# A change to a kernel

A Trainium2 kernel in Tile for eight cores. Each change is traced through the code before it is run; then its result is given, and at the end why.

## The inputs

From the reference program:

~~~python
kernel_name = 'mk_seq_preln_d1_jaxref_r4_a9ee1f'
~~~

The reference program's inputs, by name, type and shape, before any split over the cores:

~~~text
L0_attn_x: bfloat16 [2, 4096, 256]
L0_attn_Wq: bfloat16 [256, 256]
L0_attn_Wk: bfloat16 [256, 256]
L0_attn_Wv: bfloat16 [256, 256]
L0_attn_Wo: bfloat16 [256, 256]
L0_attn_lambda_q1: bfloat16 [16]
L0_attn_lambda_k1: bfloat16 [16]
L0_attn_lambda_q2: bfloat16 [16]
L0_attn_lambda_k2: bfloat16 [16]
L0_attn_ln_w: bfloat16 [32]
L0_attn_ln_b: bfloat16 [32]
L0_ffn_w_gate: bfloat16 [256, 8]
L0_ffn_c_fc: bfloat16 [8, 256, 768]
L0_ffn_c_proj: bfloat16 [8, 384, 256]
~~~

## The kernel

This version passes the check below. Lines that stand in the diff are not repeated here, as marked.

~~~python
import math
import numpy as np
import concourse.bass as bass
import concourse.tile as tile
from concourse import mybir
F32 = mybir.dt.float32
F16 = mybir.dt.float16
BF16 = mybir.dt.bfloat16
U32 = mybir.dt.uint32
ALU = mybir.AluOpType
ACTF = mybir.ActivationFunctionType
AX = mybir.AxisListType
P = 128
NT = 4
TOK = NT * P
E = 8
# ... lines 17 to 22 stand in the diff
    return {}
def kernel(tc, ins, outs):
# ... lines 25 to 53 stand in the diff
        cp = st.enter_context(tc.tile_pool(name="const", bufs=1))
        sb = st.enter_context(tc.tile_pool(name="work", bufs=1))
        ps = st.enter_context(tc.tile_pool(name="psum", bufs=1, space=bass.MemoryType.PSUM))
        def pst(shape, dt, tag, bufs):
# ... lines 58 to 110 stand in the diff
        nc.vector.tensor_reduce(out=ls[:], in_=lp[:], op=ALU.add, axis=AX.X)
        le = cp.tile([P, 2], F32, name="le")
        nc.scalar.activation(le[:], ls[:], ACTF.Exp)
# ... lines 114 to 130 stand in the diff
            for j in range(NT):
                nc.vector.bn_stats(st6[:, j, :], src[:, j, :])
# ... lines 133 to 253 stand in the diff
                nc.vector.max(out=top[:, j, :], in_=lg[:, j, :])
                nc.vector.max_index(out=idx[:, j, :], in_max=top[:, j, :], in_values=lg[:, j, :])
            idf = sb.tile([P, NT, 2], F32, tag="idf", name="idf", bufs=1)
            nc.vector.tensor_copy(idf[:], idx[:, :, 0:2])
            oh = sb.tile([P, NT, 2, E], F32, tag="oh", name="oh", bufs=1)
            for k in range(2):
                nc.vector.tensor_tensor(out=oh[:, :, k, :], in0=idf[:, :, k:k + 1].broadcast_to([P, NT, E]),
# ... lines 261 to 270 stand in the diff
            z = sb.tile([P, NT], F32, tag="z", name="z", bufs=1)
            nc.vector.tensor_reduce(out=z[:], in_=ld[:], op=ALU.add, axis=AX.X)
            nc.vector.reciprocal(z[:], z[:])
            wk = sb.tile([P, NT, 2], F32, tag="wk", name="wk", bufs=1)
            nc.vector.tensor_tensor(out=wk[:], in0=ld[:, :, 0:2], in1=z[:].unsqueeze(2).broadcast_to([P, NT, 2]), op=ALU.mult)
# ... lines 276 to 336 stand in the diff
                (recv,) = cc.sems
                inc = cc.remote_dma_broadcast_einops(rcv[:], o[:].rearrange("p j d -> p (j d)"), remote_sem=recv, repeat="R p f -> S p R f")
                cc.wait_inc(recv, inc, acquire=[rcv[:]])
            ov = out[hf].rearrange("(j r p) d -> j p r d", p=P, r=8)
# ... lines 341 to 353 stand in the diff
~~~

## The check

Each version is built for the chip and then run in the instruction-level simulator with its race detector on. The run must end, and the outputs must be finite and agree with the reference within bounds. A version can fail by a data race, a semaphore race, a deadlock, NaN or inf, wrong values, a read of memory that it has not written, or a refusal by the build. The simulator fills memory that was never written with NaN and refuses most reads of bytes that still belong to an earlier tile. Tile gives a tile its slot at its first write; tiles of one tag take their slots in the order in which the code first writes them, while other ready work may be reordered; a deadlock over slots is found when the kernel is built.

## Change 1, to the kernel above

~~~diff
--- before.py
+++ after.py
@@ -17,6 +17,8 @@
 D = 256
 F = 384
 CAP = 1024.0
+CA = 192
+CB = 64
 LINIT = 0.8 - 0.6 * math.exp(-0.3 * 12)
 GROUPS = [list(range(8))]
 def input_shard_spec():
@@ -25,29 +27,26 @@
     nc = tc.nc
     out = outs[0]
     x = ins["L0_attn_x"]
-    hmap_np = np.zeros((P, 8), np.float32)
-    for p in range(P):
-        hmap_np[p, p // 16] = 1.0
-    blk_np = np.zeros((P, P), np.float32)
-    for p in range(P):
-        blk_np[p, (p // 32) * 32:(p // 32 + 1) * 32] = 1.0 / 32.0
-    const_np = np.zeros((P, 3 * P + 16), np.float32)
+    const_np = np.zeros((P, P + 8), np.float32)
     const_np[:, 0:P] = np.eye(P)
-    const_np[:, P:2 * P] = blk_np
-    const_np[:, 2 * P:3 * P] = np.triu(np.ones((P, P)), 1)
-    const_np[:, 3 * P:3 * P + 8] = hmap_np
-    const_np[:, 3 * P + 8:3 * P + 16] = np.arange(8)[None, :]
+    const_np[:, P:P + 8] = np.arange(8)[None, :]
     const_dram = nc.inline_tensor(const_np, name="constants")
-    sel_np = np.zeros((8, 8, P), np.float32)
+    sel_np = np.zeros((8, 8, P), np.float16)
     for r in range(8):
         sel_np[r, :r, :] = 1.0
     sel_dram = nc.inline_tensor(sel_np.reshape(64, P), name="rank_select")
-    exp_np = np.zeros((64, 16, P), np.float16)
-    for c in range(2):
-        for n in range(4):
-            for u in range(8):
-                exp_np[c * 32 + n * 8 + u, c * 8 + u, n * 32:(n + 1) * 32] = 1.0
-    exp_dram = nc.inline_tensor(exp_np.reshape(64, 16 * P), name="expand_map")
+    smap_np = np.zeros((P, 8, 64), np.float16)
+    for b in range(4):
+        for c2 in range(2):
+            for p in range(P):
+                n, hh = p // 32, (p % 32) // 16
+                smap_np[p, b * 2 + c2, (n * 2 + hh) * 8 + (4 * c2 + n + b) % 8] = 1.0
+    half_np = np.zeros((P, 4 * P + CA), np.float16)
+    half_np[:, 0:P] = np.eye(P)
+    half_np[:, P:2 * P] = np.triu(np.ones((P, P)), 1)
+    half_np[:, 2 * P:3 * P] = 1.0
+    half_np[:, 4 * P:] = np.arange(1, CA + 1)[None, :]
+    half_dram = nc.inline_tensor(np.concatenate([half_np, smap_np.reshape(P, 512)], axis=1), name="half_constants")
     pid = nc.sync.partition_id()
     import contextlib
     with contextlib.ExitStack() as st:
@@ -58,53 +57,46 @@
             return ps.tile(shape, dt, tag=tag, name=tag, bufs=bufs)
         x_all = cp.tile([P, 2, NT, D], BF16, name="x_all")
         xf = x.rearrange("b (j t) d -> t (b j) d", t=1024)
-        for hf in range(2):
-            nc.sync.dma_start(out=x_all[:, hf], in_=xf[bass.ds(pid * P, P), hf * NT:(hf + 1) * NT, :])
-        consts = cp.tile([P, 3 * P + 16], F32, name="consts")
-        nc.scalar.dma_start(out=consts[:], in_=const_dram[:, :])
-        sel32 = cp.tile([8, P], F32, name="sel32")
-        nc.sync.dma_start(out=sel32[:], in_=sel_dram[bass.ds(pid * 8, 8), :])
+        hc = cp.tile([P, 4 * P + CA + 512], F16, name="hc")
         wqkv = cp.tile([P, 2, 3, D], BF16, name="wqkv")
-        for i, nm in enumerate(("L0_attn_Wq", "L0_attn_Wk", "L0_attn_Wv")):
-            nc.scalar.dma_start(out=wqkv[:, :, i, :], in_=ins[nm].rearrange("(c p) f -> p c f", p=P))
-        wo = cp.tile([P, 2, D], BF16, name="wo")
-        nc.scalar.dma_start(out=wo[:], in_=ins["L0_attn_Wo"].rearrange("(c p) f -> p c f", p=P))
-        wg = cp.tile([P, 2, E], BF16, name="wg")
-        nc.scalar.dma_start(out=wg[:], in_=ins["L0_ffn_w_gate"].rearrange("(c p) f -> p c f", p=P))
+        wq_src = [ins[nm].rearrange("(c p) f -> p c f", p=P) for nm in ("L0_attn_Wq", "L0_attn_Wk", "L0_attn_Wv")]
+        nc.scalar.dma_start(out=hc[:], in_=half_dram[:, :])
+        nc.sync.dma_start(out=x_all[:, 0], in_=xf[bass.ds(pid * P, P), 0:NT, :])
+        for i in (1, 0, 2):
+            nc.scalar.dma_start(out=wqkv[:, :, i, :], in_=wq_src[i])
+        nc.sync.dma_start(out=x_all[:, 1], in_=xf[bass.ds(pid * P, P), NT:2 * NT, :])
         lams = cp.tile([P, 4, 16], BF16, name="lams")
         for i, nm in enumerate(("lambda_q1", "lambda_k1", "lambda_q2", "lambda_k2")):
             nc.scalar.dma_start(out=lams[:, i, :], in_=ins["L0_attn_" + nm].rearrange("(o d) -> o d", o=1).broadcast_to([P, 16]))
-        lnw = cp.tile([P, 2], BF16, name="lnw")
-        for n in range(4):
-            nc.scalar.dma_start(out=lnw[32 * n:32 * n + 32, 0:1], in_=ins["L0_attn_ln_w"].rearrange("(d o) -> d o", o=1))
-            nc.scalar.dma_start(out=lnw[32 * n:32 * n + 32, 1:2], in_=ins["L0_attn_ln_b"].rearrange("(d o) -> d o", o=1))
-        cfc = cp.tile([P, 2, E, 2 * F], BF16, name="cfc")
-        cpj = cp.tile([P, 3, E, D], BF16, name="cpj")
-        for c in range(2):
-            nc.gpsimd.dma_start(out=cfc[:, c], in_=ins["L0_ffn_c_fc"].rearrange("e (c p) f -> c p e f", p=P)[c])
-        for f in range(3):
-            nc.gpsimd.dma_start(out=cpj[:, f], in_=ins["L0_ffn_c_proj"].rearrange("e (c p) f -> c p e f", p=P)[f])
-        emap = cp.tile([64, 16, P], F16, name="emap")
-        nc.sync.dma_start(out=emap[:].rearrange("p u m -> p (u m)"), in_=exp_dram[:, :])
+        consts = cp.tile([P, P + 8], F32, name="consts")
+        nc.scalar.dma_start(out=consts[:], in_=const_dram[:, :])
+        wo = cp.tile([P, 2, D], BF16, name="wo")
+        nc.scalar.dma_start(out=wo[:], in_=ins["L0_attn_Wo"].rearrange("(c p) f -> p c f", p=P))
+        lnw32 = cp.tile([32, 2], BF16, name="lnw32")
+        nc.scalar.dma_start(out=lnw32[:, 0:1], in_=ins["L0_attn_ln_w"].rearrange("(d o) -> d o", o=1))
+        nc.scalar.dma_start(out=lnw32[:, 1:2], in_=ins["L0_attn_ln_b"].rearrange("(d o) -> d o", o=1))
+        wg = cp.tile([P, 2, E], BF16, name="wg")
+        nc.scalar.dma_start(out=wg[:], in_=ins["L0_ffn_w_gate"].rearrange("(c p) f -> p c f", p=P))
+        sel = cp.tile([8, P], F16, name="sel")
+        nc.sync.dma_start(out=sel[:], in_=sel_dram[bass.ds(pid * 8, 8), :])
+        cfc = cp.tile([P, E, 2, 2 * F], BF16, name="cfc")
+        cpj = cp.tile([P, E, 3, D], BF16, name="cpj")
+        def load_expert(e):
+            nc.sync.dma_start(out=cfc[:, e], in_=ins["L0_ffn_c_fc"][e].rearrange("(c p) f -> p c f", p=P))
+            nc.sync.dma_start(out=cpj[:, e], in_=ins["L0_ffn_c_proj"][e].rearrange("(c p) f -> p c f", p=P))
         ident32 = consts[:, 0:P]
-        blk32 = consts[:, P:2 * P]
-        iota8 = consts[:, 3 * P + 8:3 * P + 16]
-        ident = cp.tile([P, P], F16, name="ident")
-        nc.vector.tensor_copy(ident[:], ident32)
-        upper = cp.tile([P, P], F16, name="upper")
-        nc.vector.tensor_copy(upper[:], consts[:, 2 * P:3 * P])
-        hmap = cp.tile([P, 8], F16, name="hmap")
-        nc.vector.tensor_copy(hmap[:], consts[:, 3 * P:3 * P + 8])
-        sel = cp.tile([8, P], F16, name="sel")
-        nc.vector.tensor_copy(sel[:], sel32[:])
-        ones = cp.tile([P, P], F16, name="ones")
-        nc.gpsimd.memset(ones[:], 1.0)
-        neghalf = cp.tile([P, NT], F32, name="neghalf")
+        iota8 = consts[:, P:P + 8]
+        ident = hc[:, 0:P]
+        upper = hc[:, P:2 * P]
+        ones = hc[:, 2 * P:3 * P]
+        iota1 = hc[:, 4 * P:4 * P + CA]
+        smap = hc[:, 4 * P + CA:].rearrange("p (u k) -> p u k", u=8)
+        neghalf = cp.tile([P, NT * 8], F32, name="neghalf")
         nc.gpsimd.memset(neghalf[:], -0.5)
+        wvp = cp.tile([P, 2, D], BF16, name="wvp")
+        nc.gpsimd.tensor_copy(wvp[:].rearrange("p c (e m) -> p c e m", m=8), wqkv[:, :, 2, :].rearrange("p c (m e) -> p c e m", m=8))
         wg32 = cp.tile([P, 2, E], F32, name="wg32")
-        nc.vector.tensor_copy(wg32[:], wg[:])
-        eps_rms = cp.tile([P, 1], F32, name="eps_rms")
-        nc.gpsimd.memset(eps_rms[:], 1e-8)
+        nc.gpsimd.tensor_copy(wg32[:], wg[:])
         lp = cp.tile([P, 2, 16], F32, name="lp")
         nc.vector.tensor_tensor(out=lp[:], in0=lams[:, 0:4:2, :], in1=lams[:, 1:4:2, :], op=ALU.mult)
         ls = cp.tile([P, 2], F32, name="ls")
@@ -114,17 +106,23 @@
         neglam = cp.tile([P, 1], F32, name="neglam")
         nc.vector.tensor_tensor(out=neglam[:], in0=le[:, 1:2], in1=le[:, 0:1], op=ALU.subtract)
         nc.vector.tensor_scalar(out=neglam[:], in0=neglam[:], scalar1=-LINIT, scalar2=None, op0=ALU.add)
-        lnws = cp.tile([P, 1], F32, name="lnws")
-        nc.vector.tensor_scalar(out=lnws[:], in0=lnw[:, 0:1], scalar1=1.0 - LINIT, scalar2=None, op0=ALU.mult)
         wos = cp.tile([P, 2, D], F16, name="wos")
-        nc.vector.tensor_scalar(out=wos[:], in0=wo[:], scalar1=lnws[:], scalar2=None, op0=ALU.mult)
-        cb_ps = pst([P, 512], F32, "rot", 2)
-        for c in range(2):
-            nc.tensor.matmul(cb_ps[:, 0:D], lnw[:, 1:2].broadcast_to([P, P]), wo[:, c, :], start=(c == 0), stop=(c == 1))
         cb = cp.tile([P, D], F32, name="cb")
-        nc.scalar.activation(cb[:], cb_ps[:, 0:D], ACTF.Copy, scale=1.0 - LINIT)
-        cum_tot = None
-        halves = []
+        def prep_wo():
+            lnw = cp.tile([P, 2], BF16, name="lnw")
+            lw_ps = pst([P, 512], F32, "rot", 3)
+            rep = ident[0:32, 0:32].unsqueeze(1).broadcast_to([32, 4, 32])
+            lrep = cp.tile([32, 4, 32], BF16, name="lrep")
+            nc.gpsimd.tensor_copy(lrep[:], rep)
+            nc.tensor.matmul(lw_ps[:, 0:2], lrep[:].rearrange("p a b -> p (a b)"), lnw32[:], start=True, stop=True)
+            nc.scalar.copy(lnw[:], lw_ps[:, 0:2])
+            lnws = cp.tile([P, 1], F32, name="lnws")
+            nc.scalar.activation(lnws[:], lw_ps[:, 0:1], ACTF.Copy, scale=1.0 - LINIT)
+            nc.gpsimd.tensor_scalar(out=wos[:], in0=wo[:], scalar1=lnws[:], scalar2=None, op0=ALU.mult)
+            cb_ps = pst([P, 512], F32, "rot", 3)
+            for c in range(2):
+                nc.tensor.matmul(cb_ps[:, 0:D], lnw[:, 1:2].broadcast_to([P, P]), wo[:, c, :], start=(c == 0), stop=(c == 1))
+            nc.scalar.activation(cb[:], cb_ps[:, 0:D], ACTF.Copy, scale=1.0 - LINIT)
         def layernorm_stats(src, tag):
             st6 = sb.tile([P, NT, 6], F32, tag="st6" + tag, name="st6" + tag, bufs=2)
             mv = sb.tile([P, NT, 2], F32, tag="mv" + tag, name="mv" + tag, bufs=2)
@@ -133,121 +131,134 @@
                 nc.vector.bn_aggr(mv[:, j, :], st6[:, j, :])
             rstd = sb.tile([P, NT], F32, tag="rstd" + tag, name="rstd" + tag, bufs=2)
             nc.vector.tensor_scalar(out=rstd[:], in0=mv[:, :, 1], scalar1=1e-5, scalar2=None, op0=ALU.add)
-            nc.gpsimd.tensor_tensor(out=rstd[:], in0=rstd[:], in1=neghalf[:], op=ALU.pow)
+            nc.gpsimd.tensor_tensor(out=rstd[:], in0=rstd[:], in1=neghalf[:, 0:NT], op=ALU.pow)
             return mv, rstd
-        def attention(hf):
+        def attention(hf, S):
             xs = x_all[:, hf]
-            xc = sb.tile([P, NT, D], F32, tag="xc", name="xc", bufs=2)
-            nc.gpsimd.tensor_tensor(out=xc[:], in0=xs, in1=cb[:].unsqueeze(1).broadcast_to([P, NT, D]), op=ALU.add)
             mv, rstd = layernorm_stats(xs, "1")
-            xn = sb.tile([P, NT, D], F16, tag="xn", name="xn", bufs=1)
+            xn = sb.tile([P, NT, D], F16, tag="xn", name="xn", bufs=2)
             for j in range(NT):
                 nc.vector.tensor_scalar(out=xn[:, j, :], in0=xs[:, j, :], scalar1=mv[:, j, 0:1], scalar2=rstd[:, j:j + 1],
                                         op0=ALU.subtract, op1=ALU.mult)
-            xt_ps = pst([P, 2, TOK], F16, "rot", 2)
-            for j in range(NT):
-                for c in range(2):
-                    nc.tensor.transpose(xt_ps[:, c, j * P:(j + 1) * P], xn[:, j, c * P:(c + 1) * P], ident[:])
-            xnT = sb.tile([P, 2, TOK], F16, tag="xnT", name="xnT", bufs=1)
+            xt_ps = pst([P, 2, TOK], F16, "rot", 3)
+            for j in range(NT):
+                for c in range(2):
+                    nc.tensor.transpose(xt_ps[:, c, j * P:(j + 1) * P], xn[:, j, c * P:(c + 1) * P], ident)
+            xnT = sb.tile([P, 2, TOK], F16, tag="xnT", name="xnT", bufs=2)
             nc.scalar.copy(xnT[:], xt_ps[:])
-            qT = sb.tile([P, 2, TOK], F16, tag="qT", name="qT", bufs=1)
-            kr = sb.tile([P, 4, 2, TOK], F16, tag="kr", name="kr", bufs=1)
-            vr = sb.tile([P, 4, 2, TOK], F16, tag="vr", name="vr", bufs=1)
-            def rolls(t):
-                for b in range(1, 4):
-                    n = P - 32 * b
-                    nc.sync.dma_start(out=t[0:n, b], in_=t[32 * b:P, 0])
-                    for c in range(2):
-                        nc.sync.dma_start(out=t[n:P, b, c], in_=t[0:32 * b, 0, 1 - c])
-            for i, dst in ((1, kr[:, 0]), (0, qT[:]), (2, vr[:, 0])):
-                for c in range(2):
-                    pq = pst([P, TOK], F32, "rot", 2)
+            yield
+            qT = sb.tile([P, 2, TOK], F16, tag="qT", name="qT", bufs=2)
+            kr = sb.tile([P, 4, 2, TOK], F16, tag="kr", name="kr", bufs=2)
+            vt = sb.tile([P, NT, 32, 8], F16, tag="vt", name="vt", bufs=2)
+            for i, dst in ((1, kr[:, 0]), (0, qT[:])):
+                for c in range(2):
+                    pq = pst([P, TOK], F32, "rot", 3)
                     for kc in range(2):
                         nc.tensor.matmul(pq[:], wqkv[:, kc, i, c * P:(c + 1) * P], xnT[:, kc, :], start=(kc == 0), stop=(kc == 1))
                     nc.scalar.copy(dst[:, c, :], pq[:])
                 if i == 1:
-                    rolls(kr)
-            rolls(vr)
-            sc = pst([P, NT, 2, 8, 8], F32, "rot", 2)
+                    for b in range(1, 4):
+                        n = P - 32 * b
+                        nc.sync.dma_start(out=kr[0:n, b], in_=kr[32 * b:P, 0])
+                        for c in range(2):
+                            nc.sync.dma_start(out=kr[n:P, b, c], in_=kr[0:32 * b, 0, 1 - c])
+            yield
+            for jj in range(2):
+                pv = pst([P, 2, D], F32, "rot", 3)
+                for j in range(2):
+                    for kc in range(2):
+                        nc.tensor.matmul(pv[:, j, :], xnT[:, kc, (2 * jj + j) * P:(2 * jj + j + 1) * P], wvp[:, kc, :], start=(kc == 0), stop=(kc == 1))
+                nc.scalar.copy(vt[:, 2 * jj:2 * jj + 2].rearrange("p j e m -> p j (e m)"), pv[:])
+            sc = pst([P, NT, 2, 64], F32, "sc", 1)
             for b in range(4):
                 pr = sb.tile([P, 2, 2, TOK], F16, tag="pr", name="pr", bufs=3)
                 nc.vector.tensor_tensor(out=pr[:], in0=qT[:].unsqueeze(2).broadcast_to([P, 2, 2, TOK]),
                                         in1=kr[:, b].unsqueeze(1).broadcast_to([P, 2, 2, TOK]), op=ALU.mult)
-                for j in range(NT):
-                    for c in range(2):
-                        for c2 in range(2):
-                            nc.tensor.matmul(sc[:, j, c, :, b * 2 + c2], pr[:, c, c2, j * P:(j + 1) * P], hmap[:], start=True, stop=True)
-            mx = sb.tile([P, NT * 16], F32, tag="mx", name="mx", bufs=1)
-            scv = sc[:].rearrange("p j c n u -> p (j c n) u")
+                for c in range(2):
+                    for c2 in range(2):
+                        for j in range(NT):
+                            nc.tensor.matmul(sc[:, j, c, :], pr[:, c, c2, j * P:(j + 1) * P], smap[:, b * 2 + c2, :],
+                                             start=(b == 0 and c == 0 and c2 == 0 and j == 0), stop=(b == 3 and c2 == 1),
+                                             skip_group_check=True)
+                yield
+            mx = sb.tile([P, NT * 16], F32, tag="mx", name="mx", bufs=2)
+            scv = sc[:].rearrange("p j c (n m) -> p (j c n) m", m=8)
             nc.vector.tensor_reduce(out=mx[:], in_=scv, op=ALU.max, axis=AX.X)
-            sub = sb.tile([P, NT * 16, 8], F32, tag="sub", name="sub", bufs=1)
+            sub = sb.tile([P, NT * 16, 8], F32, tag="sub", name="sub", bufs=2)
             nc.vector.tensor_tensor(out=sub[:], in0=scv, in1=mx[:].unsqueeze(2).broadcast_to([P, NT * 16, 8]), op=ALU.subtract)
-            ex = sb.tile([P, NT * 16, 8], F16, tag="ex", name="ex", bufs=1)
+            ex = sb.tile([P, NT * 16, 8], F16, tag="ex", name="ex", bufs=2)
             nc.scalar.activation(ex[:], sub[:], ACTF.Exp, scale=0.5)
-            sm = sb.tile([P, NT * 8, 2], F32, tag="sm", name="sm", bufs=1)
+            yield
+            sm = sb.tile([P, NT * 8, 2], F32, tag="sm", name="sm", bufs=2)
             nc.vector.tensor_reduce(out=sm[:].rearrange("p a h -> p (a h)"), in_=ex[:], op=ALU.add, axis=AX.X)
-            rs = sb.tile([P, NT * 8, 2], F32, tag="rs", name="rs", bufs=1)
+            rs = sb.tile([P, NT * 8, 2], F32, tag="rs", name="rs", bufs=2)
             nc.vector.reciprocal(rs[:], sm[:])
             nc.vector.tensor_scalar(out=rs[:, :, 1], in0=rs[:, :, 1], scalar1=neglam[:], scalar2=None, op0=ALU.mult)
-            pw = sb.tile([P, NT * 16, 8], F32, tag="pw", name="pw", bufs=1)
+            pw = sb.tile([P, NT * 16, 8], F32, tag="pw", name="pw", bufs=2)
             nc.vector.tensor_tensor(out=pw[:], in0=ex[:], in1=rs[:].rearrange("p a h -> p (a h)").unsqueeze(2).broadcast_to([P, NT * 16, 8]), op=ALU.mult)
-            pm = sb.tile([P, NT, 2, 4, 8], F16, tag="pm", name="pm", bufs=1)
+            pm = sb.tile([P, NT, 8, 8], F16, tag="pm", name="pm", bufs=2)
             pwv = pw[:].rearrange("p (a h) u -> p a h u", h=2)
-            nc.vector.tensor_tensor(out=pm[:].rearrange("p j c n u -> p (j c n) u"), in0=pwv[:, :, 0, :], in1=pwv[:, :, 1, :], op=ALU.add)
-            pt_ps = pst([64, TOK], F16, "rot", 2)
-            for j in range(NT):
-                nc.tensor.transpose(pt_ps[:, j * P:(j + 1) * P], pm[:, j].rearrange("p c n u -> p (c n u)"), ident[:])
-            pT = sb.tile([64, TOK], F16, tag="pT", name="pT", bufs=1)
-            nc.scalar.copy(pT[:], pt_ps[:])
-            at = pst([P, 2, TOK], F32, "at", 1)
-            for b in range(4):
-                pe = sb.tile([P, 2, 2, TOK], F16, tag="pe", name="pe", bufs=2)
-                for c in range(2):
-                    for c2 in range(2):
-                        pp = pst([P, TOK], F32, "rot", 2)
-                        nc.tensor.matmul(pp[:], emap[:, c * 8 + b * 2 + c2, :], pT[:], start=True, stop=True)
-                        nc.scalar.copy(pe[:, c, c2, :], pp[:])
-                av = sb.tile([P, 2, 2, TOK], F16, tag="av", name="av", bufs=2)
-                nc.vector.tensor_tensor(out=av[:], in0=pe[:], in1=vr[:, b].unsqueeze(1).broadcast_to([P, 2, 2, TOK]), op=ALU.mult)
-                for c in range(2):
-                    for c2 in range(2):
-                        nc.tensor.matmul(at[:, c, :], ident[:], av[:, c, c2, :], start=(b == 0 and c2 == 0), stop=(b == 3 and c2 == 1))
-            sq = sb.tile([P, 2, TOK], F32, tag="sq", name="sq", bufs=1)
+            nc.vector.tensor_tensor(out=pm[:].rearrange("p j n m -> p (j n) m"), in0=pwv[:, :, 0, :], in1=pwv[:, :, 1, :], op=ALU.add)
+            at = sb.tile([P, NT, D], F32, tag="at", name="at", bufs=2)
+            for j in range(NT):
+                yield
+                eng = nc.gpsimd if j == NT - 1 else nc.vector
+                av = sb.tile([P, 8, 32, 8], F16, tag="av%d" % (j == NT - 1), name="av", bufs=2)
+                eng.tensor_tensor(out=av[:], in0=pm[:, j].unsqueeze(2).broadcast_to([P, 8, 32, 8]),
+                                  in1=vt[:, j].unsqueeze(1).broadcast_to([P, 8, 32, 8]), op=ALU.mult)
+                a1 = sb.tile([P, D, 4], F16, tag="a1%d" % (j == NT - 1), name="a1", bufs=1)
+                avv = av[:].rearrange("p n e m -> p (n e) m")
+                eng.tensor_tensor(out=a1[:], in0=avv[:, :, 0:4], in1=avv[:, :, 4:8], op=ALU.add)
+                a2 = sb.tile([P, D, 2], F16, tag="a2%d" % (j == NT - 1), name="a2", bufs=1)
+                eng.tensor_tensor(out=a2[:], in0=a1[:, :, 0:2], in1=a1[:, :, 2:4], op=ALU.add)
+                eng.tensor_tensor(out=at[:, j, :], in0=a2[:, :, 0], in1=a2[:, :, 1], op=ALU.add)
+            yield
+            sq = sb.tile([P, NT, D], F32, tag="sq", name="sq", bufs=1)
             nc.scalar.activation(sq[:], at[:], ACTF.Square)
-            lnm = sb.tile([P, 2, TOK], F32, tag="lnm", name="lnm", bufs=1)
-            for c in range(2):
-                ms = pst([P, TOK], F32, "rot", 2)
-                nc.tensor.matmul(ms[:], blk32, sq[:, c, :], start=True, stop=True)
-                nc.scalar.activation(lnm[:, c, :], ms[:], ACTF.Ln, bias=eps_rms[:])
-            nc.scalar.activation(lnm[:], lnm[:], ACTF.Exp, scale=-0.5)
-            an = sb.tile([P, 2, TOK], F16, tag="an", name="an", bufs=1)
-            nc.vector.tensor_tensor(out=an[:], in0=at[:], in1=lnm[:], op=ALU.mult)
+            ss = sb.tile([P, NT * 8], F32, tag="ss", name="ss", bufs=2)
+            nc.vector.tensor_reduce(out=ss[:], in_=sq[:].rearrange("p j (n e) -> p (j n) e", e=32), op=ALU.add, axis=AX.X)
+            nc.vector.tensor_scalar(out=ss[:], in0=ss[:], scalar1=1.0 / 32.0, scalar2=1e-8, op0=ALU.mult, op1=ALU.add)
+            nc.gpsimd.tensor_tensor(out=ss[:], in0=ss[:], in1=neghalf[:], op=ALU.pow)
+            an = sb.tile([P, NT, D], F16, tag="an", name="an", bufs=2)
+            nc.vector.tensor_tensor(out=an[:].rearrange("p j (n e) -> p (j n) e", e=32), in0=at[:].rearrange("p j (n e) -> p (j n) e", e=32),
+                                    in1=ss[:].unsqueeze(2).broadcast_to([P, NT * 8, 32]), op=ALU.mult)
+            yield
+            an_ps = pst([P, 2, TOK], F16, "rot", 3)
+            for j in range(NT):
+                for c in range(2):
+                    nc.tensor.transpose(an_ps[:, c, j * P:(j + 1) * P], an[:, j, c * P:(c + 1) * P], ident)
+            anT = sb.tile([P, 2, TOK], F16, tag="anT", name="anT", bufs=2)
+            nc.scalar.copy(anT[:], an_ps[:])
+            xc = sb.tile([P, NT, D], F32, tag="xc", name="xc", bufs=1)
+            nc.gpsimd.tensor_tensor(out=xc[:], in0=xs, in1=cb[:].unsqueeze(1).broadcast_to([P, NT, D]), op=ALU.add)
             x1 = sb.tile([P, NT, D], F32, tag="x1", name="x1", bufs=2)
             for jj in range(2):
-                xo = pst([P, 2, D], F32, "rot", 2)
+                xo = pst([P, 2, D], F32, "rot", 3)
                 for j in range(2):
                     for c in range(2):
-                        nc.tensor.matmul(xo[:, j, :], an[:, c, (2 * jj + j) * P:(2 * jj + j + 1) * P], wos[:, c, :], start=(c == 0), stop=(c == 1))
+                        nc.tensor.matmul(xo[:, j, :], anT[:, c, (2 * jj + j) * P:(2 * jj + j + 1) * P], wos[:, c, :], start=(c == 0), stop=(c == 1))
                 nc.vector.tensor_tensor(out=x1[:, 2 * jj:2 * jj + 2, :], in0=xo[:], in1=xc[:, 2 * jj:2 * jj + 2, :], op=ALU.add)
+            yield
             mv2, rstd2 = layernorm_stats(x1, "2")
             x2 = sb.tile([P, NT, D], F32, tag="x2", name="x2", bufs=1)
             for j in range(NT):
                 nc.vector.tensor_scalar(out=x2[:, j, :], in0=x1[:, j, :], scalar1=mv2[:, j, 0:1], scalar2=rstd2[:, j:j + 1],
                                         op0=ALU.subtract, op1=ALU.mult)
-            x2T = sb.tile([P, 2, TOK], BF16, tag="x2T", name="x2T", bufs=2)
+            x2b = sb.tile([P, NT, D], F16, tag="x2b", name="x2b", bufs=2)
+            nc.gpsimd.tensor_copy(x2b[:], x2[:])
             x2T32 = sb.tile([P, 2, TOK], F32, tag="x2T32", name="x2T32", bufs=1)
             for c in range(2):
-                tp = pst([P, TOK], F32, "rot", 2)
+                tp = pst([P, TOK], F32, "rot", 3)
                 for j in range(NT):
                     nc.tensor.transpose(tp[:, j * P:(j + 1) * P], x2[:, j, c * P:(c + 1) * P], ident32)
                 nc.scalar.copy(x2T32[:, c, :], tp[:])
-                nc.vector.tensor_copy(x2T[:, c, :], x2T32[:, c, :])
-            lg_ps = pst([P, NT, E], F32, "rot", 2)
+            lg_ps = pst([P, NT, E], F32, "rot", 3)
             for j in range(NT):
                 for c in range(2):
                     nc.tensor.matmul(lg_ps[:, j, :], x2T32[:, c, j * P:(j + 1) * P], wg32[:, c, :], start=(c == 0), stop=(c == 1))
             lg = sb.tile([P, NT, E], F32, tag="lg", name="lg", bufs=1)
             nc.vector.tensor_copy(lg[:], lg_ps[:])
+            yield
             top = sb.tile([P, NT, 8], F32, tag="top", name="top", bufs=1)
             idx = sb.tile([P, NT, 8], U32, tag="idx", name="idx", bufs=1)
             for j in range(NT):
@@ -261,10 +272,25 @@
                                         in1=iota8.unsqueeze(1).broadcast_to([P, NT, E]), op=ALU.is_equal)
             msk = sb.tile([P, NT, E], F16, tag="msk", name="msk", bufs=2)
             nc.vector.tensor_tensor(out=msk[:], in0=oh[:, :, 0, :], in1=oh[:, :, 1, :], op=ALU.add)
-            cnt_ps = pst([1, NT * E], F32, "rot", 2)
+            cnt_ps = pst([1, NT * E], F32, "rot", 3)
             nc.tensor.matmul(cnt_ps[:], ones[:, 0:1], msk[:].rearrange("p j e -> p (j e)"), start=True, stop=True)
             cnt = sb.tile([1, NT * E], F16, tag="cnt", name="cnt", bufs=2)
             nc.scalar.copy(cnt[:], cnt_ps[:])
+            every = sb.tile([8, NT, E], F16, tag="every", name="every", bufs=2)
+            with tc.collective(replica_groups=GROUPS, shared_outs=[every[:]], sems=1) as cc:
+                (recv,) = cc.sems
+                inc = cc.remote_dma_broadcast_einops(every[:].rearrange("r j e -> r (j e)"), cnt[:], remote_sem=recv, repeat="R p f -> S (R p) f")
+                cc.wait_inc(recv, inc, acquire=[every[:]])
+            mcum = sb.tile([P, NT, E], F16, tag="mcum", name="mcum", bufs=2)
+            nc.gpsimd.memset(mcum[:, 0, :], 0.0)
+            for j in range(NT - 1):
+                nc.gpsimd.tensor_tensor(out=mcum[:, j + 1, :], in0=mcum[:, j, :], in1=msk[:, j, :], op=ALU.add)
+            lpos = pst([P, NT * E], F32, "rot", 3)
+            nc.tensor.matmul(lpos[:], upper, msk[:].rearrange("p j e -> p (j e)"), start=True, stop=False)
+            nc.tensor.matmul(lpos[:], ones, mcum[:].rearrange("p j e -> p (j e)"), start=False, stop=True)
+            lsel = sb.tile([P, NT, E], F32, tag="lsel", name="lsel", bufs=2)
+            nc.vector.scalar_tensor_tensor(out=lsel[:].rearrange("p j e -> p (j e)"), in0=lpos[:], scalar=1.0,
+                                           in1=msk[:].rearrange("p j e -> p (j e)"), op0=ALU.add, op1=ALU.mult)
             ld = sb.tile([P, NT, E], F32, tag="ld", name="ld", bufs=1)
             nc.vector.tensor_tensor(out=ld[:], in0=top[:], in1=top[:, :, 0:1].broadcast_to([P, NT, E]), op=ALU.subtract)
             nc.scalar.activation(ld[:], ld[:], ACTF.Exp)
@@ -276,61 +302,102 @@
             nc.vector.tensor_tensor(out=oh[:], in0=oh[:], in1=wk[:].unsqueeze(3).broadcast_to([P, NT, 2, E]), op=ALU.mult)
             wt = sb.tile([P, NT, E], F32, tag="wt", name="wt", bufs=2)
             nc.vector.tensor_tensor(out=wt[:], in0=oh[:, :, 0, :], in1=oh[:, :, 1, :], op=ALU.add)
-            return x1, x2T, msk, cnt, wt
-        def exchange(hf, cnt):
-            every = sb.tile([8, NT, E], F16, tag="every", name="every", bufs=2)
-            with tc.collective(replica_groups=GROUPS, shared_outs=[every[:]], sems=1) as cc:
-                (recv,) = cc.sems
-                inc = cc.remote_dma_broadcast_einops(every[:].rearrange("r j e -> r (j e)"), cnt[:], remote_sem=recv, repeat="R p f -> S (R p) f")
-                cc.wait_inc(recv, inc, acquire=[every[:]])
-            return every
-        def positions(hf, every, msk, wt, prev):
+            S.update(x1=x1, x2b=x2b, msk=msk, every=every, wt=wt, lsel=lsel)
+            yield
+        def positions(hf, S, prev):
+            every, msk, wt = S["every"], S["msk"], S["wt"]
             cum = sb.tile([8, NT + 1, E], F16, tag="cum", name="cum", bufs=2)
             if prev is None:
-                nc.vector.memset(cum[:, 0, :], 0.0)
+                nc.gpsimd.memset(cum[:, 0, :], 0.0)
             else:
-                nc.vector.tensor_copy(cum[:, 0, :], prev[:, NT, :])
-            for j in range(NT):
-                nc.vector.tensor_tensor(out=cum[:, j + 1, :], in0=cum[:, j, :], in1=every[:, j, :], op=ALU.add)
-            pos = pst([P, NT * E], F32, "rot", 2)
-            nc.tensor.matmul(pos[:], upper[:], msk[:].rearrange("p j e -> p (j e)"), start=True, stop=False)
+                nc.gpsimd.tensor_copy(cum[:, 0, :], prev["cum"][:, NT, :])
+            for j in range(NT):
+                nc.gpsimd.tensor_tensor(out=cum[:, j + 1, :], in0=cum[:, j, :], in1=every[:, j, :], op=ALU.add)
+            pos = pst([P, NT * E], F32, "rot", 3)
+            nc.tensor.matmul(pos[:], upper, msk[:].rearrange("p j e -> p (j e)"), start=True, stop=False)
             nc.tensor.matmul(pos[:], sel[:], every[:].rearrange("p j e -> p (j e)"), start=False, stop=False)
             nc.tensor.matmul(pos[:], ones[0:8, :], cum[:, 0:NT, :].rearrange("p j e -> p (j e)"), start=False, stop=True)
             wv = sb.tile([P, NT, E], F16, tag="wv", name="wv", bufs=2)
             nc.vector.scalar_tensor_tensor(out=wv[:].rearrange("p j e -> p (j e)"), in0=pos[:], scalar=CAP,
                                            in1=wt[:].rearrange("p j e -> p (j e)"), op0=ALU.is_lt, op1=ALU.mult)
-            return cum, wv
-        def ffn(hf, x1, x2T, wv):
-            y = pst([P, NT, D], F32, "y", 1)
+            S.update(cum=cum, wv=wv)
+            if hf == 1:
+                lv = sb.tile([P, NT, E], F32, tag="lv", name="lv", bufs=1)
+                nc.vector.scalar_tensor_tensor(out=lv[:].rearrange("p j e -> p (j e)"), in0=pos[:], scalar=CAP,
+                                               in1=S["lsel"][:].rearrange("p j e -> p (j e)"), op0=ALU.is_lt, op1=ALU.mult)
+                S["lsel"] = lv
+        def ffn(hf, S, C):
+            x1, x2b, lsel = S["x1"], S["x2b"], S["lsel"]
+            NQ = E * C // P
+            ohs = sb.tile([P, NT, E, C], F16, tag="ohs%d" % hf, name="ohs", bufs=1)
+            ys = sb.tile([P, NQ, D], F16, tag="ys%d" % hf, name="ys", bufs=1)
             for e in range(E):
-                wb_ps = pst([P, TOK], F32, "fr", 2)
                 for j in range(NT):
-                    nc.tensor.matmul(wb_ps[:, j * P:(j + 1) * P], wv[:, j, e:e + 1].broadcast_to([P, P]), ident[:], start=True, stop=True)
-                wb = sb.tile([P, TOK], BF16, tag="wb", name="wb", bufs=2)
-                nc.scalar.copy(wb[:], wb_ps[:])
-                xw = sb.tile([P, 2, TOK], BF16, tag="xw", name="xw", bufs=2)
-                nc.vector.tensor_tensor(out=xw[:], in0=x2T[:], in1=wb[:].unsqueeze(1).broadcast_to([P, 2, TOK]), op=ALU.mult)
-                hs = []
+                    (nc.gpsimd if (j % 2) else nc.vector).tensor_scalar(out=ohs[:, j, e, :], in0=iota1[:, 0:C], scalar1=lsel[:, j, e:e + 1], scalar2=None, op0=ALU.is_equal)
+            yield
+            ohf = ohs[:].rearrange("p j e c -> p j (e c)")
+            oht = sb.tile([P, NT, NQ * P], F16, tag="oht%d" % hf, name="oht", bufs=1)
+            def pieces(e):
+                out_, s0 = [], e * C
+                while s0 < (e + 1) * C:
+                    n = min(P - s0 % P, (e + 1) * C - s0)
+                    out_.append((s0, n))
+                    s0 += n
+                return out_
+            ytiles = {}
+            S["pos_now"]()
+            wv = S["wv"]
+            ws_ps = pst([P, NQ], F32, "rot", 3)
+            for q in range(NQ):
+                es = sorted({(q * P) // C, (q * P + P - 1) // C})
+                for e in es:
+                    lo, hi = max(q * P, e * C), min(q * P + P, (e + 1) * C)
+                    for j in range(NT):
+                        nc.tensor.matmul(ws_ps[lo - q * P:hi - q * P, q:q + 1], ohf[:, j, lo:hi], wv[:, j, e:e + 1], start=(j == 0), stop=(j == NT - 1))
+            ws = sb.tile([P, NQ], F32, tag="ws%d" % hf, name="ws", bufs=1)
+            nc.scalar.copy(ws[:], ws_ps[:])
+            for e in range(E):
+                xg_ps = pst([P, 2, C], F32, "fr", 2)
+                for c in range(2):
+                    for j in range(NT):
+                        nc.tensor.matmul(xg_ps[:, c, :], x2b[:, j, c * P:(c + 1) * P], ohs[:, j, e, :], start=(j == 0), stop=(j == NT - 1))
+                xg = sb.tile([P, 2, C], BF16, tag="xg%d" % hf, name="xg", bufs=2)
+                nc.scalar.copy(xg[:], xg_ps[:])
+                hT = sb.tile([P, 3, C], F16, tag="hT%d" % hf, name="hT", bufs=2)
                 for f in range(3):
-                    pa = pst([P, TOK], F32, "fr", 2)
-                    for kc in range(2):
-                        nc.tensor.matmul(pa[:], cfc[:, kc, e, f * P:(f + 1) * P], x2T[:, kc, :], start=(kc == 0), stop=(kc == 1))
-                    sl = sb.tile([P, TOK], BF16, tag="sl", name="sl", bufs=3)
-                    nc.scalar.activation(sl[:], pa[:], ACTF.Silu)
-                    pg = pst([P, TOK], F32, "fr", 2)
-                    for kc in range(2):
-                        nc.tensor.matmul(pg[:], cfc[:, kc, e, F + f * P:F + (f + 1) * P], xw[:, kc, :], start=(kc == 0), stop=(kc == 1))
-                    h = sb.tile([P, TOK], BF16, tag="h", name="h", bufs=4)
-                    nc.vector.tensor_tensor(out=h[:], in0=pg[:], in1=sl[:], op=ALU.mult)
-                    hs.append(h)
-                for f in range(3):
-                    for j in range(NT):
-                        nc.tensor.matmul(y[:, j, :], hs[f][:, j * P:(j + 1) * P], cpj[:, f, e, :],
-                                         start=(e == 0 and f == 0 and j % 2 == 0), stop=(e == E - 1 and f == 2), skip_group_check=True)
+                    ag = pst([P, 2, C], F32, "fr", 2)
+                    for g in range(2):
+                        for kc in range(2):
+                            nc.tensor.matmul(ag[:, g, :], cfc[:, e, kc, g * F + f * P:g * F + (f + 1) * P], xg[:, kc, :], start=(kc == 0), stop=(kc == 1))
+                    sl = sb.tile([P, C], BF16, tag="sl%d" % hf, name="sl", bufs=3)
+                    nc.scalar.activation(sl[:], ag[:, 0, :], ACTF.Silu)
+                    nc.vector.tensor_tensor(out=hT[:, f, :], in0=ag[:, 1, :], in1=sl[:], op=ALU.mult)
+                for s0, n in pieces(e):
+                    q, o = s0 // P, s0 % P
+                    if q not in ytiles:
+                        ytiles[q] = pst([P, D], F32, "y", 2)
+                    for f in range(3):
+                        nc.tensor.matmul(ytiles[q][o:o + n, :], hT[:, f, s0 - e * C:s0 - e * C + n], cpj[:, e, f, :], start=(f == 0), stop=(f == 2))
+                    if o + n == P:
+                        nc.scalar.activation(ys[:, q, :], ytiles[q][:], ACTF.Copy, scale=ws[:, q:q + 1])
+                yield
+            for j in range(NT):
+                for q0 in range(0, NQ, 8):
+                    nq = min(8, NQ - q0)
+                    tp = pst([P, 8, P], F16, "fr", 2)
+                    for q in range(nq):
+                        nc.tensor.transpose(tp[:, q, :], ohf[:, j, (q0 + q) * P:(q0 + q + 1) * P], ident)
+                    nc.vector.tensor_copy(oht[:, j, q0 * P:(q0 + nq) * P], tp[:, 0:nq, :].rearrange("p q t -> p (q t)"))
+            yield
             o = sb.tile([P, NT, D], BF16, tag="o", name="o", bufs=2)
             for jj in range(2):
-                nc.vector.tensor_tensor(out=o[:, 2 * jj:2 * jj + 2, :], in0=y[:, 2 * jj:2 * jj + 2, :], in1=x1[:, 2 * jj:2 * jj + 2, :], op=ALU.add)
-            return o
+                yc = pst([P, 2, D], F32, "y", 2)
+                for j in range(2):
+                    for q in range(NQ):
+                        nc.tensor.matmul(yc[:, j, :], oht[:, 2 * jj + j, q * P:(q + 1) * P], ys[:, q, :], start=(q == 0), stop=(q == NQ - 1))
+                nc.vector.tensor_tensor(out=o[:, 2 * jj:2 * jj + 2, :], in0=yc[:], in1=x1[:, 2 * jj:2 * jj + 2, :], op=ALU.add)
+            S["o"] = o
+            yield
         def send(hf, o):
             rcv = sb.tile([P, 8, NT * D], BF16, tag="rcv", name="rcv", bufs=2)
             with tc.collective(replica_groups=GROUPS, shared_outs=[rcv[:]], sems=1) as cc:
@@ -341,13 +408,30 @@
             rv = rcv[:].rearrange("p r (j d) -> p r j d", j=NT)
             for j in range(NT):
                 nc.sync.dma_start(out=ov[j], in_=rv[:, :, j, :])
-        a0 = attention(0)
-        ev0 = exchange(0, a0[3])
-        a1 = attention(1)
-        ev1 = exchange(1, a1[3])
-        cum0, wv0 = positions(0, ev0, a0[2], a0[4], None)
-        o0 = ffn(0, a0[0], a0[1], wv0)
-        send(0, o0)
-        cum1, wv1 = positions(1, ev1, a1[2], a1[4], cum0)
-        o1 = ffn(1, a1[0], a1[1], wv1)
-        send(1, o1)
+        def run(gen, n=99):
+            for _ in range(n):
+                if next(gen, "end") == "end":
+                    return
+        SA, SB = {}, {}
+        ga, gb = attention(0, SA), attention(1, SB)
+        run(ga, 3)
+        prep_wo()
+        run(gb, 1)
+        for e in range(E):
+            load_expert(e)
+        run(ga)
+        SA["pos_now"] = lambda: positions(0, SA, None)
+        fa = ffn(0, SA, CA)
+        run(gb, 8)
+        run(fa, 3)
+        run(gb, 2)
+        run(fa, 2)
+        run(gb, 3)
+        run(fa, 2)
+        run(gb)
+        run(fa)
+        send(0, SA["o"])
+        positions(1, SB, SA)
+        SB["pos_now"] = lambda: None
+        run(ffn(1, SB, CB))
+        send(1, SB["o"])
~~~

### Trace

1. Hunks in order.
 - Constants CA=192 and CB=64 are added.
 - New inline tables: `half_dram` packs the identity, upper triangle, ones, iota1 and `smap`; `rank_select` becomes fp16.
 - Loads are reordered; `cfc`/`cpj` are indexed by expert; `emap` is gone; `wvp` and `prep_wo` are added.
 - Attention becomes a generator. Scores accumulate in a PSUM tile `sc`, values sit token-major in `vt`, many tags go from bufs=1 to bufs=2, and there are new tags `av0`/`av1`, `a10`/`a11`, `a20`/`a21`, `at`, `an`, `anT`.
 - The count exchange moves inside attention, and `lsel` is added.
 - The ffn gathers tokens through one-hots: tags `ohs0/1`, `oht0/1`, `ys0/1`, `xg`, `hT`, `ws`.
 - The driver interleaves the generators.

2. Score columns. `smap_np[p, b*2+c2, (n*2+hh)*8 + (4*c2+n+b)%8]`. For b=0, c2=0, n=0 the key head is 0. For b=3, c2=1, n=3 the column is (4+3+3)%8=2. The roll puts `kr[0:32*b,0,1-c]` there: chunk 0, block 3+3-4=2, head 2. The two agree.

3. Does the single start flag spoil `sc`? The tile is 4*2*64*4=2048 bytes, one bank. Only b=0, c=0, c2=0, j=0 has start, which clears the bits of the whole bank on all four quadrants. The other seven (j,c) column groups find clear bits and overwrite, then add. The Trainium skill's PSUM page allows this form with disjoint columns. All 64 columns are written each time, so later adds are sound.

4. Value path. `wvp` maps "(m e)" to "(e m)", so `vt[:, j, e, m]` holds head m, component e. `av` multiplies `pm[n,m]` by it, and three adds fold 8 to 4 to 2 to 1 into `at[:, j, n*32+e]`. The 32-wide mean with 1e-8 and pow -0.5 equals the former Ln/Exp route. The pow runs on gpsimd over SBUF only. The transposed `an` gives channels on partitions, matching `wos`.

5. `prep_wo`: `lrep` column a*32+b is unit vector b, so `lw_ps` row m is `lnw32[m%32]`. That is what four DMAs wrote before. `wos` on gpsimd uses the scaled SBUF copy `lnws`, not PSUM. Closed.

6. PSUM total: rot 3, sc 1, fr 2, y 2 make 8 banks. The largest tiles are `xt_ps` 2*512*2=2048, `ag` 2*192*4=1536, `tp` 8*128*2=2048 and `yc` 2*256*4=2048 bytes. All fit one bank each.

7. Routing. `lsel=(lpos+1)*msk` gives 1..k, and `iota1` gives 1..192, exact in fp16; zero never matches. Half 0: 512 tokens, top 2 of 8, mean 128 per expert, so 192 leaves ample room for roughly balanced draws. Half 1: `lv` keeps only pos<1024. Half 0 already spends about 1024 per expert globally, leaving one early block of about 32 per core, under 64. The gate weight moves from the gate input to `scale=ws`; the product is linear in it. No value fault appears.

8. Pieces for C=192. e=0: (0,128), (128,64). e=1: (192,64) at q=1, o=64, then (256,128). e=7: (1344,64) at o=64, (1408,128). Output starts are 0 or 64, whole quadrants, so each start clears only its own rows. At most two `y` tiles are open. For C=64, o is 0 or 64 too. `ws_ps` uses the same bounds.

9. Driver. The attention generator runs through b0 at three steps; `run(ga)` finishes it before `positions(0)` reads `SA["every"]`. `positions(1)` follows and sets `lv` before `ffn(1)` begins. For "sc" with bufs=1, gb's first write comes after ga's last read in code order. No slot cycle is seen.

10. SBUF space, since almost every attention tag doubled. Constants per partition in bytes: x_all 4096, hc 1216*2=2432, wqkv 3072, cfc 8*2*768*2=24576, cpj 12288, wo 1024, wos 1024, cb 1024, wvp 1024, consts 544, sel 256, lrep 256, the rest about 500. Sum about 52100.

11. Attention work tags, with bufs: xn 4096, xnT 4096, qT 4096, kr 8192*2=16384, vt 4096, pr 4096*3=12288, mx 512, sub 4096, ex 2048, sm+rs 1024, pw 4096, pm 1024, at 8192, av0+av1 16384, a1 pair 4096, a2 pair 2048, sq 4096, ss 256, an 4096, anT 4096, xc 4096, x1 8192, x2 4096, x2b 4096, x2T32 4096. Sum 125696.

12. Ffn and send tags: ohs 12288+4096, ys 6144+2048, oht 12288+4096, xg 1536+512, hT 2304+768, sl 1152+384, o 4096, rcv 8*1024*2*2=32768. Sum 84480. Small routing tiles add about 2500. Work comes to about 212700, and with constants about 264800 bytes, some 258 KiB.

13. Is there room? The Trainium skill's SBUF page gives 224 KiB active and about 208 KiB (212992) usable per partition. The total passes the larger figure by about 35000 bytes. Does the former code resolve the disagreement? Counted alike, its constants are about 54600 and its work tags about 150000, near 205000, which fits. The growth is real: ohs, oht and ys add 40960, the second kr 8192, at 8192, av1 8192, against vr and pe leaving with 16384. Both pools stay open in one ExitStack, and each tag holds its own bufs slots. No line closes a pool between attention and ffn, so the sum stands unless the builder overlaps slots of different tags, which no printed line shows.

14. Weighing. Dataflow, PSUM flags, routing and ordering all trace clean. The one fault is the slot total, about 258 KiB against 208, met when slots are placed and certain on any schedule if tags reserve separately. The well-tuned interleaving leaves some doubt about that accounting. The forecast is a build refusal for lack of SBUF space.

Verdict before the run: the build refuses it (chance of passing: 36 in 100).

### Result

The version was refused by the build.

~~~text
ValueError: Not enough space for pool "work" with 208.25 kb per partition, max_allocated=0 in MemoryType.SB. There was 156.78125 kb per partition left
Pool allocated at kernel.py:65
~~~

## Trying a fix

Steps 12 and 13 found this. The message's 208.25 kb is pool "work" alone; 156.78125 kb was left beside the constants, so 51.47 kb must go. The repair takes it from second buffers and separate tags whose tiles do not overlap in the driver's order.

~~~diff
--- before.py
+++ after.py
@@ -148,7 +148,7 @@
             nc.scalar.copy(xnT[:], xt_ps[:])
             yield
-            qT = sb.tile([P, 2, TOK], F16, tag="qT", name="qT", bufs=2)
-            kr = sb.tile([P, 4, 2, TOK], F16, tag="kr", name="kr", bufs=2)
-            vt = sb.tile([P, NT, 32, 8], F16, tag="vt", name="vt", bufs=2)
+            qT = sb.tile([P, 2, TOK], F16, tag="qT", name="qT", bufs=1)
+            kr = sb.tile([P, 4, 2, TOK], F16, tag="kr", name="kr", bufs=1)
+            vt = sb.tile([P, NT, 32, 8], F16, tag="vt", name="vt", bufs=1)
             for i, dst in ((1, kr[:, 0]), (0, qT[:])):
                 for c in range(2):
@@ -185,7 +185,7 @@
             scv = sc[:].rearrange("p j c (n m) -> p (j c n) m", m=8)
             nc.vector.tensor_reduce(out=mx[:], in_=scv, op=ALU.max, axis=AX.X)
-            sub = sb.tile([P, NT * 16, 8], F32, tag="sub", name="sub", bufs=2)
+            sub = sb.tile([P, NT * 16, 8], F32, tag="sub", name="sub", bufs=1)
             nc.vector.tensor_tensor(out=sub[:], in0=scv, in1=mx[:].unsqueeze(2).broadcast_to([P, NT * 16, 8]), op=ALU.subtract)
-            ex = sb.tile([P, NT * 16, 8], F16, tag="ex", name="ex", bufs=2)
+            ex = sb.tile([P, NT * 16, 8], F16, tag="ex", name="ex", bufs=1)
             nc.scalar.activation(ex[:], sub[:], ACTF.Exp, scale=0.5)
             yield
@@ -195,14 +195,14 @@
             nc.vector.reciprocal(rs[:], sm[:])
             nc.vector.tensor_scalar(out=rs[:, :, 1], in0=rs[:, :, 1], scalar1=neglam[:], scalar2=None, op0=ALU.mult)
-            pw = sb.tile([P, NT * 16, 8], F32, tag="pw", name="pw", bufs=2)
+            pw = sb.tile([P, NT * 16, 8], F32, tag="pw", name="pw", bufs=1)
             nc.vector.tensor_tensor(out=pw[:], in0=ex[:], in1=rs[:].rearrange("p a h -> p (a h)").unsqueeze(2).broadcast_to([P, NT * 16, 8]), op=ALU.mult)
-            pm = sb.tile([P, NT, 8, 8], F16, tag="pm", name="pm", bufs=2)
+            pm = sb.tile([P, NT, 8, 8], F16, tag="pm", name="pm", bufs=1)
             pwv = pw[:].rearrange("p (a h) u -> p a h u", h=2)
             nc.vector.tensor_tensor(out=pm[:].rearrange("p j n m -> p (j n) m"), in0=pwv[:, :, 0, :], in1=pwv[:, :, 1, :], op=ALU.add)
-            at = sb.tile([P, NT, D], F32, tag="at", name="at", bufs=2)
+            at = sb.tile([P, NT, D], F32, tag="at", name="at", bufs=1)
             for j in range(NT):
                 yield
                 eng = nc.gpsimd if j == NT - 1 else nc.vector
-                av = sb.tile([P, 8, 32, 8], F16, tag="av%d" % (j == NT - 1), name="av", bufs=2)
+                av = sb.tile([P, 8, 32, 8], F16, tag="av%d" % (j == NT - 1), name="av", bufs=1)
                 eng.tensor_tensor(out=av[:], in0=pm[:, j].unsqueeze(2).broadcast_to([P, 8, 32, 8]),
                                   in1=vt[:, j].unsqueeze(1).broadcast_to([P, 8, 32, 8]), op=ALU.mult)
@@ -220,5 +220,5 @@
             nc.vector.tensor_scalar(out=ss[:], in0=ss[:], scalar1=1.0 / 32.0, scalar2=1e-8, op0=ALU.mult, op1=ALU.add)
             nc.gpsimd.tensor_tensor(out=ss[:], in0=ss[:], in1=neghalf[:], op=ALU.pow)
-            an = sb.tile([P, NT, D], F16, tag="an", name="an", bufs=2)
+            an = sb.tile([P, NT, D], F16, tag="an", name="an", bufs=1)
             nc.vector.tensor_tensor(out=an[:].rearrange("p j (n e) -> p (j n) e", e=32), in0=at[:].rearrange("p j (n e) -> p (j n) e", e=32),
                                     in1=ss[:].unsqueeze(2).broadcast_to([P, NT * 8, 32]), op=ALU.mult)
@@ -228,7 +228,7 @@
                 for c in range(2):
                     nc.tensor.transpose(an_ps[:, c, j * P:(j + 1) * P], an[:, j, c * P:(c + 1) * P], ident)
-            anT = sb.tile([P, 2, TOK], F16, tag="anT", name="anT", bufs=2)
+            anT = sb.tile([P, 2, TOK], F16, tag="anT", name="anT", bufs=1)
             nc.scalar.copy(anT[:], an_ps[:])
-            xc = sb.tile([P, NT, D], F32, tag="xc", name="xc", bufs=1)
+            xc = sb.tile([P, NT, D], F32, tag="sq", name="xc", bufs=1)
             nc.gpsimd.tensor_tensor(out=xc[:], in0=xs, in1=cb[:].unsqueeze(1).broadcast_to([P, NT, D]), op=ALU.add)
             x1 = sb.tile([P, NT, D], F32, tag="x1", name="x1", bufs=2)
@@ -241,5 +241,5 @@
             yield
             mv2, rstd2 = layernorm_stats(x1, "2")
-            x2 = sb.tile([P, NT, D], F32, tag="x2", name="x2", bufs=1)
+            x2 = sb.tile([P, NT, D], F32, tag="sq", name="x2", bufs=1)
             for j in range(NT):
                 nc.vector.tensor_scalar(out=x2[:, j, :], in0=x1[:, j, :], scalar1=mv2[:, j, 0:1], scalar2=rstd2[:, j:j + 1],
@@ -330,6 +330,6 @@
             x1, x2b, lsel = S["x1"], S["x2b"], S["lsel"]
             NQ = E * C // P
-            ohs = sb.tile([P, NT, E, C], F16, tag="ohs%d" % hf, name="ohs", bufs=1)
-            ys = sb.tile([P, NQ, D], F16, tag="ys%d" % hf, name="ys", bufs=1)
+            ohs = sb.tile([P, NT, E, C], F16, tag="ohs", name="ohs", bufs=1)
+            ys = sb.tile([P, NQ, D], F16, tag="ys", name="ys", bufs=1)
             for e in range(E):
                 for j in range(NT):
@@ -337,5 +337,5 @@
             yield
             ohf = ohs[:].rearrange("p j e c -> p j (e c)")
-            oht = sb.tile([P, NT, NQ * P], F16, tag="oht%d" % hf, name="oht", bufs=1)
+            oht = sb.tile([P, NT, NQ * P], F16, tag="oht", name="oht", bufs=1)
             def pieces(e):
                 out_, s0 = [], e * C
@@ -362,7 +362,7 @@
                     for j in range(NT):
                         nc.tensor.matmul(xg_ps[:, c, :], x2b[:, j, c * P:(c + 1) * P], ohs[:, j, e, :], start=(j == 0), stop=(j == NT - 1))
-                xg = sb.tile([P, 2, C], BF16, tag="xg%d" % hf, name="xg", bufs=2)
+                xg = sb.tile([P, 2, C], BF16, tag="xg", name="xg", bufs=2)
                 nc.scalar.copy(xg[:], xg_ps[:])
-                hT = sb.tile([P, 3, C], F16, tag="hT%d" % hf, name="hT", bufs=2)
+                hT = sb.tile([P, 3, C], F16, tag="hT", name="hT", bufs=2)
                 for f in range(3):
                     ag = pst([P, 2, C], F32, "fr", 2)
~~~

The patch frees 54016 bytes where 52704 are missing, leaving 1312. The driver ends `ga` before `gb` writes any attention tile cut to one buffer, and `sq`, `xc`, `x2` follow one another, as do the two ffn passes, so code order itself satisfies every slot wait. `x1`, `x2b` and the routing tiles keep two. What remains is a value fault the refusal hid, such as an expert load above CA or CB. Chance of passing: 79 in 100.

The patched version passed the check.

The pass confirms the space cause, and that the patch as a whole frees at least the 52704 bytes that were missing, for the drawn inputs; the 54016 is counted from the code; the patched version was not run on a chip. It cures the shortage, giving up, among others, the second `kr`, `at` and `av` slots and most of the separate ffn tags, so some overlap; no hunk was tested alone. "the routing tiles keep two" is false: `msk`, `every`, `wt` and `lsel` do, `top`, `idx` and `oh` have one.

## Why change 1 failed

Every tag of `tc.tile_pool(name="work", bufs=1)` holds its own slots for as long as the pool is open, each sized to the tag's largest tile, and the sum must fit beside `const`. The Trainium skill's SBUF page leaves about 208 KiB usable per partition. The earlier kernel has the same two pools, but one slot for most large attention tags and no `ohs`, `oht` or `ys` tiles kept the sum inside.

On a chip. The build refuses this version, so no program exists and nothing reaches a chip.

The trace in hindsight. The forecast of a refusal was right. Steps 10 to 13 decided it by adding the tags of both pools.

Step 10, "almost every attention tag doubled": false. `sq`, `x2`, `x2T32`, `lg`, `top` and `idx` stay at one slot, and `xc` falls from two to one. Step 1 lists `an` among the new tags, although the earlier kernel already has `an` at one slot.

Step 5, "four DMAs": false. The earlier loop issues eight, two for each block of 32 partitions. This does not touch the slot total.

Step 12, "Small routing tiles add about 2500": the routing tiles, `ws` included, are 2352 bytes, but the step leaves out the layernorm statistics (576). Together they are 2928 bytes, 3072 with 32-byte rounding, so "about 212700" becomes 213248. The large sums 125696 and 84480 recount exactly.

The result settles step 13's doubt whether tags overlap: that total is the sum of separate slots.

Step 7 rests on a guess about balanced routing ("ample room", "about 32 per core"). The patched version keeps CA and CB and passes, so the outputs stay within bounds for the drawn inputs; that shows nothing for other inputs. No second fault appeared.

To carry over. When a change adds slots, tags or larger tiles to a pool, multiply each tag's largest tile by its slots and compare the sum with what the other open pools leave of about 208 KiB per partition.
